# A change to a kernel

A Trainium2 kernel in Tile for eight cores. Each change is traced through the code before it is run; then its result is given, and at the end why.

## The inputs

From the reference program:

~~~python
kernel_name = 'mk_recurrent_d1_jaxref_r8_866521'
~~~

The reference program's inputs, by name, type and shape, before any split over the cores:

~~~text
L0_attn_x: bfloat16 [4, 1024, 128]
L0_attn_w_qkv: bfloat16 [384, 128]
L0_attn_b_qkv: bfloat16 [384]
L0_attn_w_lepe: bfloat16 [128, 1, 3]
L0_attn_b_lepe: bfloat16 [128]
L0_ffn_g_shared: bfloat16 [128]
L0_ffn_W1_s: bfloat16 [2, 128, 512]
L0_ffn_b1_s: bfloat16 [2, 512]
L0_ffn_W2_s: bfloat16 [2, 512, 128]
L0_ffn_b2_s: bfloat16 [2, 128]
L0_ffn_g_routed: bfloat16 [128]
L0_ffn_W1_r: bfloat16 [8, 128, 512]
L0_ffn_b1_r: bfloat16 [8, 512]
L0_ffn_W2_r: bfloat16 [8, 512, 128]
L0_ffn_b2_r: bfloat16 [8, 128]
L0_ffn_centroids: bfloat16 [128, 8]
~~~

## The kernel

This version passes the check below. Lines that stand in the diff are not repeated here, as marked.

~~~python
# ... lines 1 to 12 stand in the diff
NH = 16
NG = 4
NE = 10
SHIFT = 75.0
def input_shard_spec():
    return {"L0_attn_x": (("core_a", "core_b"), None, None)}
def _tables():
    n = np.arange(1024, dtype=np.float32)[:, None]
    div = np.exp(np.arange(0, 8, 2, dtype=np.float32) * (-np.log(10000.0) / 8)).astype(np.float32)
    ang = (n * div).astype(np.float32)
    sin, cos = np.sin(ang), np.cos(ang)
    cs = np.repeat(cos, 2, axis=1)
    sn = np.repeat(sin, 2, axis=1)
    sn[:, 0::2] *= -1.0
    tok = np.arange(128)[:, None] * 4 + np.arange(4)[None, :]
    out = np.zeros((2, 128, 194), np.float32)
    ind = np.zeros((2, 3, 512), np.float32)
    for h in range(2):
        order = np.concatenate([tok + 512 * h, tok + 512 * (1 - h)], axis=1)
        kc, ks = cs[order], sn[order]
        out[h, :, 0:64] = kc.reshape(128, 64)
        out[h, :, 64:128] = ks.reshape(128, 64)
        sc = np.float32(1.0 / np.sqrt(8.0))
        out[h, :, 128:160] = (kc[:, :4] * sc).reshape(128, 32)
        out[h, :, 160:192] = (ks[:, :4] * sc).reshape(128, 32)
        out[h, :, 192] = float(h == 1)
        out[h, :, 193] = float(h == 0)
        own = (tok + 512 * h).T.reshape(512)
        ind[h, 0] = own != 0
        ind[h, 1] = own != 1023
        ind[h, 2] = 1.0
    return out, ind
def kernel(tc, ins, outs):
    nc = tc.nc
    x = ins["L0_attn_x"]
    out = outs[0]
# ... lines 49 to 290 stand in the diff
            nc.vector.reciprocal(ss[:], ss[:])
            for t in range(NQ):
                nc.vector.max(out=m8[:, t, :], in_=sg[:, t, :])
            nc.vector.tensor_tensor(out=gate32[:], in0=sg[:], in1=m8[:, :, 1:2].to_broadcast([128, NQ, 8]), op=ALU.is_ge)
            nc.vector.tensor_tensor(out=gate32[:], in0=gate32[:], in1=sg[:], op=ALU.mult)
# ... lines 296 to 318 stand in the diff
            nc.vector.tensor_copy(wl[:], lp[:, 0:3, :])
            nc.vector.tensor_copy(vecT[:], lp[:, 3, :])
# ... lines 321 to 329 stand in the diff
                nc.tensor.matmul(lps[:, t, :], lhsT=left, rhs=wl[:, 0, :], start=True, stop=False)
                nc.tensor.matmul(lps[:, t, :], lhsT=xnT[:, t, :], rhs=wl[:, 1, :], start=False, stop=False)
# ... lines 332 to 394 stand in the diff
~~~

## The check

Each version is built for the chip and then run in the instruction-level simulator with its race detector on. The run must end, and the outputs must be finite and agree with the reference within bounds. A version can fail by a data race, a semaphore race, a deadlock, NaN or inf, wrong values, a read of memory that it has not written, or a refusal by the build. The simulator fills memory that was never written with NaN and refuses most reads of bytes that still belong to an earlier tile. Tile gives a tile its slot at its first write; tiles of one tag take their slots in the order in which the code first writes them, while other ready work may be reordered; a deadlock over slots is found when the kernel is built.

## Change 1, to the kernel above

~~~diff
--- before.py
+++ after.py
@@ -1,12 +1,13 @@
 import numpy as np
 from concourse import bass, mybir
 import concourse.masks as masks
-from concourse.bass_isa import ReduceOp
+from contextlib import ExitStack
 AF = mybir.ActivationFunctionType
 ALU = mybir.AluOpType
 AX = mybir.AxisListType
 F32 = mybir.dt.float32
 BF16 = mybir.dt.bfloat16
+I32 = mybir.dt.int32
 C = 128
 NK = 8
 NQ = 4
@@ -49,242 +50,268 @@
     tab_np, ind_np = _tables()
     tab_d = nc.inline_tensor(tab_np, name="rope_tab")
     ind_d = nc.inline_tensor(ind_np, name="lepe_ind")
+    def after(a, b):
+        tc.add_manual_dep(a.ins, b.ins.name, mybir.DependencyInfo(mybir.DependencyClass.NoSync, mybir.DependencyReason.DATA), reason="order")
     pid = nc.sync.partition_id()
     half = pid % 2
     oth = 1 - half
-    from contextlib import ExitStack
     es = ExitStack()
     with es:
         P = es.enter_context(tc.sbuf_pool(name="const", bufs=1))
         W2 = es.enter_context(tc.sbuf_pool(name="work", bufs=2))
         PP = es.enter_context(tc.sbuf_pool(name="pp", bufs=6))
         PS = es.enter_context(tc.psum_pool(name="ps", bufs=3))
-        PM = es.enter_context(tc.psum_pool(name="pm", bufs=2))
+        PA = es.enter_context(tc.psum_pool(name="pa", bufs=1))
+        def sbank(shape, dt, name):
+            return PS.tile(shape, dt, name=name, tag="s")
+        def abank(shape, dt, name):
+            return PA.tile(shape, dt, name=name, tag="a")
+        def mbank(shape, dt, name):
+            return PA.tile(shape, dt, name=name, tag="m")
         x_sb = P.tile([128, NK, C], BF16, name="x_sb")
         xf = x[0, :, :]
         nc.sync.dma_start(out=x_sb[:, 0:4, :], in_=xf[bass.ds(half * 512, 512), :].rearrange("(p t) c -> p t c", t=4))
-        wq_sb = P.tile([128, 3, C], BF16, name="wq_sb")
-        nc.scalar.dma_start(out=wq_sb[:], in_=ins["L0_attn_w_qkv"][:, :].rearrange("(s p) c -> p s c", p=128))
         nc.sync.dma_start(out=x_sb[:, 4:8, :], in_=xf[bass.ds(oth * 512, 512), :].rearrange("(p t) c -> p t c", t=4))
-        brow = P.tile([128, 384], BF16, name="brow")
-        nc.vector.memset(brow[:], 0.0)
-        nc.scalar.dma_start(out=brow[0:1, :], in_=ins["L0_attn_b_qkv"][:].unsqueeze(0))
-        tab = P.tile([128, 194], F32, name="tab")
-        nc.sync.dma_start(out=tab[:], in_=tab_d[bass.ds(half, 1), :, :].rearrange("o p f -> (o p) f"))
-        cent = P.tile([128, 8], BF16, name="cent")
-        nc.scalar.dma_start(out=cent[:], in_=ins["L0_ffn_centroids"][:, :])
-        indt = P.tile([128, 512], BF16, name="indt")
-        ind32 = P.tile([128, 512], F32, name="ind32")
-        nc.gpsimd.memset(ind32[:], 0.0)
-        nc.sync.dma_start(out=ind32[0:3, :], in_=ind_d[bass.ds(half, 1), :, :].rearrange("o p f -> (o p) f"))
-        cols = P.tile([128, 8], BF16, name="cols")
-        nc.scalar.dma_start(out=cols[:, 0:3], in_=ins["L0_attn_w_lepe"][:, 0, :])
-        nc.scalar.dma_start(out=cols[:, 3:4], in_=ins["L0_attn_b_lepe"][:].unsqueeze(1))
-        nc.scalar.dma_start(out=cols[:, 4:5], in_=ins["L0_attn_b_qkv"][256:384].unsqueeze(1))
-        nc.sync.dma_start(out=cols[:, 5:6], in_=ins["L0_ffn_g_shared"][:].unsqueeze(1))
-        nc.sync.dma_start(out=cols[:, 6:7], in_=ins["L0_ffn_g_routed"][:].unsqueeze(1))
+        vrow = P.tile([44, C], BF16, name="vrow")
+        nc.scalar.dma_start(out=vrow[0:8, :], in_=ins["L0_ffn_b1_s"][:, :].rearrange("e (k h) -> (e k) h", h=128))
+        nc.scalar.dma_start(out=vrow[8:40, :], in_=ins["L0_ffn_b1_r"][:, :].rearrange("e (k h) -> (e k) h", h=128))
+        nc.scalar.dma_start(out=vrow[40:41, :], in_=ins["L0_ffn_g_shared"][:].unsqueeze(0))
+        nc.scalar.dma_start(out=vrow[41:42, :], in_=ins["L0_ffn_g_routed"][:].unsqueeze(0))
+        nc.scalar.dma_start(out=vrow[42:43, :], in_=ins["L0_attn_b_lepe"][:].unsqueeze(0))
+        nc.scalar.dma_start(out=vrow[43:44, :], in_=ins["L0_attn_b_qkv"][256:384].unsqueeze(0))
         w1 = P.tile([128, NE, 512], BF16, name="w1")
         w2 = P.tile([128, NE, 4, C], BF16, name="w2")
         nc.sync.dma_start(out=w1[:, 0:2, :], in_=ins["L0_ffn_W1_s"][:, :, :].rearrange("e c h -> c e h"))
-        nc.sync.dma_start(out=w1[:, 2:10, :], in_=ins["L0_ffn_W1_r"][:, :, :].rearrange("e c h -> c e h"))
-        b1r = P.tile([40, C], BF16, name="b1r")
-        nc.sync.dma_start(out=b1r[0:8, :], in_=ins["L0_ffn_b1_s"][:, :].rearrange("e (k h) -> (e k) h", h=128))
-        nc.sync.dma_start(out=b1r[8:40, :], in_=ins["L0_ffn_b1_r"][:, :].rearrange("e (k h) -> (e k) h", h=128))
+        wq_sb = P.tile([128, 3, C], BF16, name="wq_sb")
+        nc.sync.dma_start(out=wq_sb[:], in_=ins["L0_attn_w_qkv"][:, :].rearrange("(s p) c -> p s c", p=128))
+        brow = P.tile([128, 256], BF16, name="brow")
+        nc.vector.memset(brow[:], 0.0)
+        nc.vector.memset(brow[0:2, :], 2.0)
+        nc.scalar.dma_start(out=brow[0:1, :], in_=ins["L0_attn_b_qkv"][0:256].unsqueeze(0))
+        tab = P.tile([128, 194], F32, name="tab")
+        nc.sync.dma_start(out=tab[:], in_=tab_d[bass.ds(half, 1), :, :].rearrange("o p f -> (o p) f"))
+        nc.sync.dma_start(out=w1[:, 2:6, :], in_=ins["L0_ffn_W1_r"][0:4, :, :].rearrange("e c h -> c e h"))
+        nc.sync.dma_start(out=w1[:, 6:10, :], in_=ins["L0_ffn_W1_r"][4:8, :, :].rearrange("e c h -> c e h"))
+        cent = P.tile([128, 8], BF16, name="cent")
+        nc.sync.dma_start(out=cent[:], in_=ins["L0_ffn_centroids"][:, :])
+        wle = P.tile([128, 3], BF16, name="wle")
+        nc.sync.dma_start(out=wle[:], in_=ins["L0_attn_w_lepe"][:, 0, :])
         nc.sync.dma_start(out=w2[:, 0:2, :, :], in_=ins["L0_ffn_W2_s"][:, :, :].rearrange("e (k h) c -> h e k c", h=128))
         nc.sync.dma_start(out=w2[:, 2:10, :, :], in_=ins["L0_ffn_W2_r"][:, :, :].rearrange("e (k h) c -> h e k c", h=128))
         b2 = P.tile([128, C], BF16, name="b2")
         nc.gpsimd.memset(b2[:], 0.0)
         nc.sync.dma_start(out=b2[0:8, :], in_=ins["L0_ffn_b2_r"][:, :])
         nc.sync.dma_start(out=b2[8:10, :], in_=ins["L0_ffn_b2_s"][:, :])
+        indt = P.tile([128, 512], BF16, name="indt")
+        ind32 = P.tile([128, 512], F32, name="ind32")
+        nc.gpsimd.memset(ind32[:], 0.0)
+        nc.sync.dma_start(out=ind32[0:3, :], in_=ind_d[bass.ds(half, 1), :, :].rearrange("o p f -> (o p) f"))
         nc.scalar.preload_act_table_set("natural_log_exp_and_others")
         ident = P.tile([128, 128], BF16, name="ident")
         masks.make_identity(nc, ident[:])
         ones0 = P.tile([128, 128], BF16, name="ones0")
         nc.vector.memset(ones0[:], 0.0)
-        nc.vector.memset(ones0[0:1, :], 1.0)
+        nc.vector.memset(ones0[0:2, :], 1.0)
+        ones = P.tile([128, 128], BF16, name="ones")
+        nc.vector.memset(ones[:], 1.0)
+        cst = P.tile([128, 2], F32, name="cst")
+        nc.vector.memset(cst[:, 0:1], -1.0)
+        nc.vector.memset(cst[:, 1:2], -0.5)
+        kaug = P.tile([128, NK, NH, 32], BF16, name="kaug")
+        qaug = P.tile([128, NQ, NH, 32], BF16, name="qaug")
+        nc.gpsimd.memset(qaug[:, :, :, 24:32], 0.0)
+        nc.gpsimd.memset(kaug[:, :, :, 24:32], 1.0)
+        vaug = P.tile([128, NK, NH, 9], BF16, name="vaug")
+        nc.gpsimd.memset(vaug[:, :, :, 8:9], 1.0)
+        eps2 = float(np.finfo(np.float32).eps)
         st = P.tile([128, NK, 6], F32, name="st")
-        for t in range(NK):
-            nc.vector.bn_stats(out=st[:, t, :], in_=x_sb[:, t, :])
         sa = P.tile([128, NK], F32, name="sa")
         sd = P.tile([128, NK], F32, name="sd")
         sv = P.tile([128, NK], F32, name="sv")
-        r1 = P.tile([128, NK], F32, name="r1")
-        nb = P.tile([128, NK], F32, name="nb")
-        nc.vector.tensor_tensor(out=sa[:], in0=st[:, :, 1], in1=st[:, :, 4], op=ALU.add)
-        nc.vector.tensor_tensor(out=sd[:], in0=st[:, :, 1], in1=st[:, :, 4], op=ALU.subtract)
-        nc.vector.tensor_tensor(out=sv[:], in0=st[:, :, 2], in1=st[:, :, 5], op=ALU.add)
-        nc.vector.tensor_tensor(out=sd[:], in0=sd[:], in1=sd[:], op=ALU.mult)
-        nc.vector.scalar_tensor_tensor(out=sv[:], in0=sd[:], scalar=32.0, in1=sv[:], op0=ALU.mult, op1=ALU.add)
-        epst = P.tile([128, 2], F32, name="epst")
-        nc.vector.memset(epst[:, 0:1], 1e-5)
-        nc.vector.memset(epst[:, 1:2], float(np.finfo(np.float32).eps))
-        lnv = P.tile([128, NK], F32, name="lnv")
-        nc.scalar.activation(lnv[:], sv[:], AF.Ln, bias=epst[:, 0:1], scale=1.0 / 128.0)
-        nc.scalar.activation(r1[:], lnv[:], AF.Exp, scale=-0.5)
-        nc.vector.scalar_tensor_tensor(out=nb[:], in0=sa[:], scalar=-0.5, in1=r1[:], op0=ALU.mult, op1=ALU.mult)
+        rs2 = P.tile([128, 3, 4], F32, name="rs2")
+        nb = P.tile([128, 3, 4], F32, name="nb")
         xn = P.tile([128, NK, C], BF16, name="xn")
+        xr = P.tile([128, NQ, C], BF16, name="xr")
+        xnT = P.tile([128, NK, C], BF16, name="xnT")
+        xrS = P.tile([128, NQ, C], BF16, name="xrS")
+        xrR = P.tile([128, NQ, C], BF16, name="xrR")
+        def stats(t0):
+            ts = slice(t0, t0 + 4)
+            for t in range(t0, t0 + 4):
+                nc.vector.bn_stats(out=st[:, t, :], in_=x_sb[:, t, :])
+            nc.vector.tensor_tensor(out=sd[:, ts], in0=st[:, ts, 1], in1=st[:, ts, 4], op=ALU.subtract)
+            nc.vector.tensor_tensor(out=sv[:, ts], in0=st[:, ts, 2], in1=st[:, ts, 5], op=ALU.add)
+            nc.vector.scalar_tensor_tensor(out=sd[:, ts], in0=sd[:, ts], scalar=32.0, in1=sd[:, ts], op0=ALU.mult, op1=ALU.mult)
+            nc.vector.tensor_tensor(out=sv[:, ts], in0=sd[:, ts], in1=sv[:, ts], op=ALU.add)
+            nc.vector.tensor_tensor(out=sa[:, ts], in0=st[:, ts, 1], in1=st[:, ts, 4], op=ALU.add)
+        lnv = P.tile([128, 3, 4], F32, name="lnv")
+        stats(0)
+        nc.vector.tensor_scalar(out=lnv[:, 0, :], in0=sv[:, 0:4], scalar1=1.0 / 128, scalar2=1e-5, op0=ALU.mult, op1=ALU.add)
+        nc.vector.tensor_scalar(out=lnv[:, 2, :], in0=sv[:, 0:4], scalar1=(1.0 + eps2) / 128, scalar2=1e-5 * eps2, op0=ALU.mult, op1=ALU.add)
+        nc.scalar.activation(lnv[:, 0::2, :], lnv[:, 0::2, :], AF.Ln)
+        act_r = nc.scalar.activation(rs2[:, 0::2, :], lnv[:, 0::2, :], AF.Exp, scale=-0.5)
+        nc.vector.scalar_tensor_tensor(out=nb[:, 0::2, :], in0=sa[:, 0:4].unsqueeze(1).to_broadcast([128, 2, 4]), scalar=-0.5, in1=rs2[:, 0::2, :], op0=ALU.mult, op1=ALU.mult)
+        for t in range(NQ):
+            nc.vector.tensor_scalar(out=xr[:, t, :], in0=x_sb[:, t, :], scalar1=rs2[:, 2, t:t + 1], scalar2=nb[:, 2, t:t + 1], op0=ALU.mult, op1=ALU.add)
+        vt_ps = mbank([128, 44], BF16, "vt_ps")
+        nc.tensor.transpose(vt_ps[:], vrow[:], ident[0:44, 0:44])
+        fcols = P.tile([128, 44], F32, name="fcols")
+        nc.vector.tensor_copy(fcols[:], vt_ps[:])
+        xr_ps = abank([128, NQ, C], BF16, "xr_ps")
+        for t in range(NQ):
+            nc.tensor.transpose(xr_ps[:, t, :], xr[:, t, :], ident[:])
+        nc.vector.tensor_scalar(out=xrS[:], in0=xr_ps[:], scalar1=fcols[:, 40:41], scalar2=None, op0=ALU.mult)
+        nc.vector.tensor_scalar(out=xrR[:], in0=xr_ps[:], scalar1=fcols[:, 41:42], scalar2=None, op0=ALU.mult)
+        hts = [P.tile([128, 4, 512], BF16, name=f"ht{e}") for e in range(NE)]
+        gelu_last = [None]
+        def up(e):
+            src = xrS if e < 2 else xrR
+            for cp in range(2):
+                hp = sbank([128, 2, 512], F32, "hp")
+                for j in range(2):
+                    c = 2 * cp + j
+                    nc.tensor.matmul(hp[:, j, :], lhsT=w1[:, e, 128 * c:128 * c + 128], rhs=src[:].rearrange("p t c -> p (t c)"), start=True, stop=True)
+                    gelu_last[0] = nc.scalar.activation(hts[e][:, c, :], hp[:, j, :], AF.Gelu, bias=fcols[:, 4 * e + c:4 * e + c + 1])
+        up(0)
+        stats(4)
+        nc.vector.tensor_scalar(out=lnv[:, 1, :], in0=sv[:, 4:8], scalar1=1.0 / 128, scalar2=1e-5, op0=ALU.mult, op1=ALU.add)
+        nc.gpsimd.tensor_tensor(out=rs2[:, 1, :], in0=lnv[:, 1, :], in1=cst[:, 1:2].to_broadcast([128, 4]), op=ALU.pow)
+        nc.vector.scalar_tensor_tensor(out=nb[:, 1, :], in0=sa[:, 4:8], scalar=-0.5, in1=rs2[:, 1, :], op0=ALU.mult, op1=ALU.mult)
         for t in range(NK):
-            nc.vector.tensor_scalar(out=xn[:, t, :], in0=x_sb[:, t, :], scalar1=r1[:, t:t + 1], scalar2=nb[:, t:t + 1], op0=ALU.mult, op1=ALU.add)
-        xnT = P.tile([128, NK, C], BF16, name="xnT")
-        xt_ps = PM.tile([128, NK, C], BF16, name="xt_ps", tag="m")
+            nc.vector.tensor_scalar(out=xn[:, t, :], in0=x_sb[:, t, :], scalar1=rs2[:, t // 4, t % 4:t % 4 + 1], scalar2=nb[:, t // 4, t % 4:t % 4 + 1], op0=ALU.mult, op1=ALU.add)
+        wT = P.tile([128, 384], BF16, name="wT")
+        wt_ps = mbank([128, 3, C], BF16, "wt_ps")
+        for s in range(3):
+            nc.tensor.transpose(wt_ps[:, s, :], wq_sb[:, s, :], ident[:])
+        nc.vector.tensor_copy(wT[:], wt_ps[:].rearrange("p s c -> p (s c)"))
+        xt_ps = abank([128, NK, C], BF16, "xt_ps")
         for t in range(NK):
             nc.tensor.transpose(xt_ps[:, t, :], xn[:, t, :], ident[:])
-        nc.vector.tensor_copy(xnT[:, 0:4, :], xt_ps[:, 0:4, :])
-        nc.scalar.copy(xnT[:, 4:8, :], xt_ps[:, 4:8, :])
-        wT = P.tile([128, 384], BF16, name="wT")
-        wt_ps = PM.tile([128, NK, C], BF16, name="wt_ps", tag="m")
-        for s in range(3):
-            nc.tensor.transpose(wt_ps[:, s, :], wq_sb[:, s, :], ident[:])
-        nc.scalar.copy(wT[:], wt_ps[:, 0:3, :].rearrange("p s c -> p (s c)"))
-        k_ps = PS.tile([128, NK, C], F32, name="k_ps", tag="s")
-        q_ps = PS.tile([128, NQ, C], F32, name="q_ps", tag="s")
-        v_ps = PS.tile([128, NK, C], F32, name="v_ps", tag="s")
+        nc.vector.tensor_copy(xnT[:], xt_ps[:])
+        k_ps = sbank([128, NK, C], F32, "k_ps")
         for b in range(2):
             nc.tensor.matmul(k_ps[:, 4 * b:4 * b + 4, :], lhsT=ones0[:], rhs=brow[:, 128:256].unsqueeze(1).to_broadcast([128, 4, 128]), start=True, stop=False, skip_group_check=True)
             for t in range(4 * b, 4 * b + 4):
                 nc.tensor.matmul(k_ps[:, t, :], lhsT=xnT[:, t, :], rhs=wT[:, 128:256], start=False, stop=True, skip_group_check=True)
+        phk = P.tile([128, NK, NH, 8], F32, name="phk")
+        phq = P.tile([128, NQ, NH, 8], F32, name="phq")
+        def elu(ps, ph, nt):
+            e = P.tile([128, nt, C], F32, name=f"e{nt}")
+            nc.scalar.activation(e[:], ps, AF.Tanh, bias=cst[:, 0:1], scale=0.5)
+            nc.vector.tensor_scalar(out=e[:], in0=e[:], scalar1=0.0, scalar2=1.0, op0=ALU.min, op1=ALU.subtract)
+            nc.vector.reciprocal(e[:], e[:])
+            nc.vector.scalar_tensor_tensor(out=ph[:].rearrange("p t h d -> p t (h d)"), in0=e[:], scalar=-2.0, in1=ps, op0=ALU.mult, op1=ALU.max)
+        elu(k_ps[:], phk, NK)
+        up(1)
+        q_ps = sbank([128, NQ, C], F32, "q_ps")
         nc.tensor.matmul(q_ps[:], lhsT=ones0[:], rhs=brow[:, 0:128].unsqueeze(1).to_broadcast([128, 4, 128]), start=True, stop=False, skip_group_check=True)
         for t in range(NQ):
             nc.tensor.matmul(q_ps[:, t, :], lhsT=xnT[:, t, :], rhs=wT[:, 0:128], start=False, stop=True, skip_group_check=True)
+        elu(q_ps[:], phq, NQ)
+        up(2)
+        v_ps = sbank([128, NK, C], F32, "v_ps")
         for t in range(NK):
             nc.tensor.matmul(v_ps[:, t, :], lhsT=xnT[:, t, :], rhs=wT[:, 256:384], start=True, stop=True)
-        phk = P.tile([128, NK, C], F32, name="phk")
-        phq = P.tile([128, NQ, C], F32, name="phq")
-        ek = P.tile([128, NK, C], F32, name="ek")
-        eq = P.tile([128, NQ, C], F32, name="eq")
-        kaug = [P.tile([128, NK, 4, 32], BF16, name=f"kaug{i}") for i in range(2)]
-        qaug = [P.tile([128, NQ, 4, 32], BF16, name=f"qaug{i}") for i in range(2)]
-        for i in range(2):
-            nc.gpsimd.memset(kaug[i][:], 0.0)
-            nc.gpsimd.memset(kaug[i][:, :, :, 24:25], 1.0)
-            nc.gpsimd.memset(qaug[i][:], 0.0)
-        vaug = P.tile([128, NK, NH, 9], BF16, name="vaug")
-        nc.gpsimd.memset(vaug[:, :, :, 8:9], 1.0)
-        def hs(g):
-            return slice(32 * g, 32 * g + 32)
-        def elu(g0, g1):
-            s = slice(32 * g0, 32 * g1)
-            nc.scalar.activation(ek[:, :, s], k_ps[:, :, s], AF.Exp)
-            nc.scalar.activation(eq[:, :, s], q_ps[:, :, s], AF.Exp)
-            nc.vector.tensor_scalar_min(ek[:, :, s], ek[:, :, s], 1.0)
-            nc.vector.tensor_scalar_min(eq[:, :, s], eq[:, :, s], 1.0)
-            nc.vector.scalar_tensor_tensor(out=phk[:, :, s], in0=k_ps[:, :, s], scalar=1.0, in1=ek[:, :, s], op0=ALU.add, op1=ALU.max)
-            nc.vector.scalar_tensor_tensor(out=phq[:, :, s], in0=q_ps[:, :, s], scalar=1.0, in1=eq[:, :, s], op0=ALU.add, op1=ALU.max)
-        def rope(ph, nt, tco, aug, is_q, g):
-            s = hs(g)
-            src = ph[:, :, s]
-            t1 = W2.tile([128, nt, 4, 8], F32, name=f"t1_{nt}")
-            t2 = W2.tile([128, nt, 4, 8], F32, name=f"t2_{nt}")
-            src4 = src.rearrange("p t (h d) -> p t h d", d=8)
-            ct = tab[:, tco:tco + nt * 8].rearrange("p (t d) -> p t d", d=8).unsqueeze(2).to_broadcast([128, nt, 4, 8])
+        for b in range(2):
+            nc.vector.tensor_copy(vaug[:, 4 * b:4 * b + 4, :, 0:8], v_ps[:, 4 * b:4 * b + 4, :].rearrange("p t (h d) -> p t h d", d=8))
+        def rope(ph, nt, tco, aug, is_q):
+            t2 = P.tile([128, nt, NH, 8], F32, name=f"t2_{nt}")
+            ct = tab[:, tco:tco + nt * 8].rearrange("p (t d) -> p t d", d=8).unsqueeze(2).to_broadcast([128, nt, NH, 8])
             so = tco + nt * 8
-            stt = tab[:, so:so + nt * 8].rearrange("p (t d) -> p t d", d=8).unsqueeze(2).to_broadcast([128, nt, 4, 8])
-            nc.vector.tensor_tensor(out=t1[:], in0=src4, in1=ct, op=ALU.mult)
+            stt = tab[:, so:so + nt * 8].rearrange("p (t d) -> p t d", d=8).unsqueeze(2).to_broadcast([128, nt, NH, 8])
+            nc.vector.tensor_scalar(out=ph[:], in0=ph[:], scalar1=1.0, scalar2=None, op0=ALU.subtract)
             for par in range(2):
-                nc.gpsimd.tensor_tensor(out=t2[:, :, :, par::2], in0=src4[:, :, :, 1 - par::2], in1=stt[:, :, :, par::2], op=ALU.mult)
-            nc.vector.tensor_tensor(out=t1[:], in0=t1[:], in1=t2[:], op=ALU.add)
+                nc.gpsimd.tensor_tensor(out=t2[:, :, :, par::2], in0=ph[:, :, :, 1 - par::2], in1=stt[:, :, :, par::2], op=ALU.mult)
+            nc.vector.tensor_tensor(out=ph[:], in0=ph[:], in1=ct, op=ALU.mult)
+            nc.vector.tensor_tensor(out=ph[:], in0=ph[:], in1=t2[:], op=ALU.add)
             ho = (0, 8) if is_q else (0, 16)
             lo = 16 if is_q else 8
-            nc.vector.tensor_copy(aug[:, :, :, ho[0]:ho[0] + 8], t1[:])
-            nc.gpsimd.tensor_copy(aug[:, :, :, ho[1]:ho[1] + 8], t1[:])
-            nc.vector.tensor_tensor(out=aug[:, :, :, lo:lo + 8], in0=t1[:], in1=aug[:, :, :, 0:8], op=ALU.subtract)
-        kT, qT = {}, {}
-        def prep(g):
-            s = hs(g)
-            ka, qa = kaug[g % 2], qaug[g % 2]
-            sqk = W2.tile([128, NK, 4, 8], F32, name="sqk")
-            sqq = W2.tile([128, NQ, 4, 8], F32, name="sqq")
-            nc.scalar.activation(sqk[:], phk[:, :, s].rearrange("p t (h d) -> p t h d", d=8), AF.Square)
-            nc.scalar.activation(sqq[:], phq[:, :, s].rearrange("p t (h d) -> p t h d", d=8), AF.Square)
-            nk = W2.tile([128, NK, 4], F32, name="nk")
-            nq = W2.tile([128, NQ, 4], F32, name="nq")
-            nc.vector.tensor_reduce(out=nk[:], in_=sqk[:], axis=AX.X, op=ALU.add)
-            mk = W2.tile([128, 4], F32, name="mk")
-            nc.vector.tensor_reduce(out=mk[:], in_=nk[:].rearrange("p t h -> p h t"), axis=AX.X, op=ALU.max)
-            mka = W2.tile([128, 4], F32, name="mka")
-            nc.gpsimd.partition_all_reduce(mka[:], mk[:], 128, ReduceOp.max)
-            nc.vector.tensor_reduce(out=nq[:], in_=sqq[:], axis=AX.X, op=ALU.add)
-            rope(phk, NK, 0, ka, False, g)
-            rope(phq, NQ, 128, qa, True, g)
-            nc.vector.tensor_tensor(out=nq[:], in0=nq[:], in1=mka[:].unsqueeze(1).to_broadcast([128, NQ, 4]), op=ALU.mult)
-            nc.scalar.activation(nq[:], nq[:], AF.Ln, scale=0.125)
-            nc.scalar.activation(nq[:], nq[:], AF.Exp, scale=0.5)
-            nc.vector.tensor_scalar(out=qa[:, :, :, 24], in0=nq[:], scalar1=-1.0, scalar2=SHIFT, op0=ALU.mult, op1=ALU.add)
-            kt = W2.tile([128, NK, C], BF16, name="kt")
-            qt = W2.tile([128, NQ, C], BF16, name="qt")
-            ktp = PM.tile([128, NK, C], BF16, name="ktp", tag="m")
+            nc.vector.tensor_copy(aug[:, :, :, ho[0]:ho[0] + 8], ph[:])
+            nc.vector.tensor_tensor(out=aug[:, :, :, lo:lo + 8], in0=ph[:], in1=aug[:, :, :, 0:8], op=ALU.subtract)
+            nc.gpsimd.tensor_copy(aug[:, :, :, ho[1]:ho[1] + 8], aug[:, :, :, 0:8])
+            nc.gpsimd.tensor_tensor(out=t2[:], in0=ph[:], in1=ph[:], op=ALU.mult)
+            n2 = P.tile([128, nt, NH], F32, name=f"n2_{nt}")
+            nc.vector.tensor_reduce(out=n2[:], in_=t2[:], axis=AX.X, op=ALU.add)
+            return n2
+        nk = rope(phk, NK, 0, kaug, False)
+        up(3)
+        nq = rope(phq, NQ, 128, qaug, True)
+        up(4)
+        mk = P.tile([128, NH], F32, name="mk")
+        nc.vector.tensor_reduce(out=mk[:], in_=nk[:].rearrange("p t h -> p h t"), axis=AX.X, op=ALU.max)
+        mkb = P.tile([128, NH], BF16, name="mkb")
+        nc.vector.tensor_scalar(out=mkb[:], in0=mk[:], scalar1=1.01, scalar2=None, op0=ALU.mult)
+        mk_ps = mbank([16, 128], BF16, "mk_ps")
+        nc.tensor.transpose(mk_ps[:], mkb[:], ident[:])
+        mkx = P.tile([16, 1], F32, name="mkx")
+        nc.vector.tensor_reduce(out=mkx[:], in_=mk_ps[:], axis=AX.X, op=ALU.max)
+        mkd = P.tile([16, NH], BF16, name="mkd")
+        nc.vector.tensor_scalar(out=mkd[:], in0=ident[0:16, 0:16], scalar1=mkx[:], scalar2=None, op0=ALU.mult)
+        mb_ps = mbank([128, NH], F32, "mb_ps")
+        nc.tensor.matmul(mb_ps[:], lhsT=ones[0:16, :], rhs=mkd[:], start=True, stop=True)
+        z = P.tile([128, NQ, NH], F32, name="z")
+        y0 = P.tile([128, NQ, NH], F32, name="y0")
+        yi = P.tile([128, NQ, NH], F32, name="yi")
+        nc.vector.tensor_tensor(out=z[:], in0=nq[:], in1=mb_ps[:].unsqueeze(1).to_broadcast([128, NQ, NH]), op=ALU.mult)
+        nc.vector.tensor_scalar(out=y0[:].bitcast(I32), in0=z[:].bitcast(I32), scalar1=0.5, scalar2=float(0x1FBD1DF5), op0=ALU.mult, op1=ALU.add)
+        for _ in range(2):
+            nc.vector.reciprocal(yi[:], y0[:])
+            nc.vector.tensor_tensor(out=yi[:], in0=yi[:], in1=z[:], op=ALU.mult)
+            nc.vector.tensor_tensor(out=y0[:], in0=y0[:], in1=yi[:], op=ALU.add)
+            nc.vector.tensor_scalar(out=y0[:], in0=y0[:], scalar1=0.5, scalar2=None, op0=ALU.mult)
+        nc.vector.tensor_scalar(out=qaug[:, :, :, 24], in0=y0[:], scalar1=-1.0, scalar2=SHIFT, op0=ALU.mult, op1=ALU.add)
+        kT, qT = [], []
+        def trans(g):
+            hsl = slice(4 * g, 4 * g + 4)
+            kt = P.tile([128, NK, C], BF16, name=f"kt{g}")
+            qt = P.tile([128, NQ, C], BF16, name=f"qt{g}")
+            ktp = abank([128, NK, C], BF16, "ktp")
             for t in range(NK):
-                nc.tensor.transpose(ktp[:, t, :], ka[:, t, :, :].rearrange("p h d -> p (h d)"), ident[:])
+                nc.tensor.transpose(ktp[:, t, :], kaug[:, t, hsl, :].rearrange("p h d -> p (h d)"), ident[:])
             nc.vector.tensor_copy(kt[:], ktp[:])
-            qtp = PM.tile([128, NK, C], BF16, name="qtp", tag="m")
-            for t in range(NQ):
-                nc.tensor.transpose(qtp[:, t, :], qa[:, t, :, :].rearrange("p h d -> p (h d)"), ident[:])
-            nc.vector.tensor_copy(qt[:], qtp[:, 0:NQ, :])
-            kT[g], qT[g] = kt, qt
-        elu(0, 1)
-        prep(0)
-        elu(1, 4)
-        nc.vector.tensor_copy(vaug[:, 0:4, :, 0:8], v_ps[:, 0:4, :].rearrange("p t (h d) -> p t h d", d=8))
-        nc.vector.tensor_copy(vaug[:, 4:8, :, 0:8], v_ps[:, 4:8, :].rearrange("p t (h d) -> p t h d", d=8))
-        att = P.tile([128, NQ, NH, 8], F32, name="att")
-        def attend(g):
-            av = PM.tile([128, NQ, 4, 9], F32, name="av", tag="m")
-            first = True
-            for kc in range(NK):
-                for hp in range(2):
-                    s = PS.tile([128, 2, 512], F32, name="s", tag="s")
-                    for j in range(2):
-                        h = 2 * hp + j
-                        nc.tensor.matmul(s[:, j, :], lhsT=kT[g][32 * h:32 * h + 25, kc, :], rhs=qT[g][32 * h:32 * h + 25, :, :].rearrange("p t c -> p (t c)"), start=True, stop=True)
-                    p = PP.tile([128, 2, 512], BF16, name="p")
-                    nc.scalar.activation(p[:], s[:], AF.Exp)
-                    for j in range(2):
-                        h = 2 * hp + j
-                        for t in range(NQ):
-                            nc.tensor.matmul(av[:, t, h, :], lhsT=p[:, j, 128 * t:128 * t + 128], rhs=vaug[:, kc, 4 * g + h, :], start=first, stop=(kc == NK - 1), skip_group_check=True)
-                            first = False
-            rs = W2.tile([128, NQ, 4], F32, name="rs")
-            nc.vector.reciprocal(rs[:], av[:, :, :, 8])
-            nc.vector.tensor_tensor(out=att[:, :, 4 * g:4 * g + 4, :], in0=av[:, :, :, 0:8], in1=rs[:].unsqueeze(3).to_broadcast([128, NQ, 4, 8]), op=ALU.mult)
+            qtp = mbank([128, NQ, C], BF16, "qtp")
+            for t in range(NQ):
+                nc.tensor.transpose(qtp[:, t, :], qaug[:, t, hsl, :].rearrange("p h d -> p (h d)"), ident[:])
+            nc.vector.tensor_copy(qt[:], qtp[:])
+            kT.append(kt)
+            qT.append(qt)
+        trans(0)
+        for e in range(5, 8):
+            up(e)
+        trans(1)
+        up(8)
+        trans(2)
+        up(9)
+        trans(3)
         gate = P.tile([128, NQ, 16], BF16, name="gate")
         gate32 = P.tile([128, NQ, 8], F32, name="gate32")
-        xrT = P.tile([128, NQ, C], BF16, name="xrT")
         xh = P.tile([128, NQ, C], F32, name="xh")
-        b1t = P.tile([128, 40], F32, name="b1t")
         wl = P.tile([128, 3, C], BF16, name="wl")
         vecT = P.tile([128, C], BF16, name="vecT")
-        fcols = P.tile([128, 8], F32, name="fcols")
         lep = P.tile([128, NQ, C], F32, name="lep")
         facc = P.tile([128, NQ, C], F32, name="facc")
         sh3 = P.tile([128, 2, C], BF16, name="sh3")
-        def ffn_prep():
-            nc.vector.tensor_copy(fcols[:, 0:7], cols[:, 0:7])
+        gT = P.tile([128, NQ, C], BF16, name="gT")
+        exp_first = []
+        def router():
             xl = P.tile([128, NQ, C], BF16, name="xl")
-            xr = P.tile([128, NQ, C], BF16, name="xr")
-            z = P.tile([128, NQ], F32, name="z")
-            nc.vector.tensor_tensor(out=z[:], in0=r1[:, 0:4], in1=r1[:, 0:4], op=ALU.mult)
-            nc.vector.scalar_tensor_tensor(out=z[:], in0=z[:], scalar=1.0 / 128.0, in1=sv[:, 0:4], op0=ALU.mult, op1=ALU.mult)
-            nc.scalar.activation(z[:], z[:], AF.Ln, bias=epst[:, 1:2])
-            nc.scalar.activation(z[:], z[:], AF.Exp, scale=-0.5)
-            for t in range(NQ):
-                nc.vector.tensor_scalar(out=xh[:, t, :], in0=x_sb[:, t, :], scalar1=r1[:, t:t + 1], scalar2=nb[:, t:t + 1], op0=ALU.mult, op1=ALU.add)
-                nc.vector.tensor_scalar(out=xr[:, t, :], in0=xh[:, t, :], scalar1=z[:, t:t + 1], scalar2=None, op0=ALU.mult)
-            nc.vector.tensor_tensor(out=xl[:], in0=xh[:], in1=xn[:, 0:4, :], op=ALU.subtract)
-            tp = PM.tile([128, NK, C], BF16, name="tp", tag="m")
-            for t in range(NQ):
-                nc.tensor.transpose(tp[:, t, :], xr[:, t, :], ident[:])
-                nc.tensor.transpose(tp[:, 4 + t, :], xl[:, t, :], ident[:])
-            nc.vector.tensor_copy(xrT[:], tp[:, 0:4, :])
+            for t in range(NQ):
+                nc.gpsimd.tensor_scalar(out=xh[:, t, :], in0=x_sb[:, t, :], scalar1=rs2[:, 0, t:t + 1], scalar2=nb[:, 0, t:t + 1], op0=ALU.mult, op1=ALU.add)
+            nc.gpsimd.tensor_tensor(out=xl[:], in0=xh[:], in1=xn[:, 0:4, :], op=ALU.subtract)
+            tp = mbank([128, NQ, C], BF16, "tp")
+            for t in range(NQ):
+                nc.tensor.transpose(tp[:, t, :], xl[:, t, :], ident[:])
             xlT = P.tile([128, NQ, C], BF16, name="xlT")
-            nc.vector.tensor_copy(xlT[:], tp[:, 4:8, :])
-            lg = PM.tile([128, NQ, 8], F32, name="lg", tag="m")
+            nc.vector.tensor_copy(xlT[:], tp[:])
+            lg = mbank([128, NQ, 8], F32, "lg")
             for t in range(NQ):
                 nc.tensor.matmul(lg[:, t, :], lhsT=xnT[:, t, :], rhs=cent[:], start=True, stop=False)
                 nc.tensor.matmul(lg[:, t, :], lhsT=xlT[:, t, :], rhs=cent[:], start=False, stop=True)
             sg = P.tile([128, NQ, 8], F32, name="sg")
             m8 = P.tile([128, NQ, 8], F32, name="m8")
             ss = P.tile([128, NQ], F32, name="ss")
-            nc.scalar.activation(sg[:], lg[:], AF.Exp, scale=-1.0)
+            i = nc.scalar.activation(sg[:], lg[:], AF.Exp, scale=-1.0)
+            after(i, gelu_last[0])
             nc.vector.tensor_scalar_add(sg[:], sg[:], 1.0)
             nc.vector.reciprocal(sg[:], sg[:])
             nc.vector.tensor_reduce(out=ss[:], in_=sg[:], axis=AX.X, op=ALU.add)
@@ -296,23 +323,52 @@
             nc.vector.tensor_tensor(out=gate32[:], in0=gate32[:], in1=ss[:].unsqueeze(2).to_broadcast([128, NQ, 8]), op=ALU.mult)
             nc.gpsimd.memset(gate[:], 1.0)
             nc.vector.tensor_copy(gate[:, :, 0:8], gate32[:])
-            bp = PM.tile([128, 40], BF16, name="bp", tag="m")
-            nc.tensor.transpose(bp[:], b1r[:], ident[0:40, 0:40])
-            nc.vector.tensor_copy(b1t[:], bp[:])
-            nc.vector.tensor_scalar(out=w1[:, 0:2, :], in0=w1[:, 0:2, :], scalar1=fcols[:, 5:6], scalar2=None, op0=ALU.mult)
-            nc.vector.tensor_scalar(out=w1[:, 2:10, :], in0=w1[:, 2:10, :], scalar1=fcols[:, 6:7], scalar2=None, op0=ALU.mult)
+            nc.gpsimd.memset(gT[:], 0.0)
+            gp = mbank([16, NQ, C], BF16, "gp")
+            for t in range(NQ):
+                nc.tensor.transpose(gp[:, t, :], gate[:, t, :], ident[:])
+            nc.vector.tensor_copy(gT[0:16, :, :], gp[:])
+        def shared():
+            ysh = mbank([128, NQ, C], F32, "ysh")
+            for t in range(NQ):
+                nc.tensor.matmul(ysh[:, t, :], lhsT=gT[:, t, :], rhs=b2[:], start=True, stop=False)
+                for e in range(2):
+                    for c in range(4):
+                        nc.tensor.matmul(ysh[:, t, :], lhsT=hts[e][:, c, 128 * t:128 * t + 128], rhs=w2[:, e, c, :], start=False, stop=(e == 1 and c == 3))
+            nc.vector.tensor_tensor(out=facc[:], in0=ysh[:], in1=xh[:], op=ALU.add)
+        def down(e):
+            def f():
+                ht = hts[2 + e]
+                y = mbank([128, NQ, C], F32, "y")
+                for t in range(NQ):
+                    for c in range(4):
+                        nc.tensor.matmul(y[:, t, :], lhsT=ht[:, c, 128 * t:128 * t + 128], rhs=w2[:, 2 + e, c, :], start=(c == 0), stop=(c == 3))
+                for t in range(NQ):
+                    nc.vector.scalar_tensor_tensor(out=facc[:, t, :], in0=y[:, t, :], scalar=gate32[:, t, e:e + 1], in1=facc[:, t, :], op0=ALU.mult, op1=ALU.add)
+            return f
+        def silu():
+            sl = P.tile([128, NQ, C], F32, name="sl")
+            nc.scalar.activation(sl[:], facc[:], AF.Exp, scale=-1.0)
+            nc.vector.tensor_scalar_add(sl[:], sl[:], 1.0)
+            nc.vector.reciprocal(sl[:], sl[:])
+            nc.vector.tensor_tensor(out=facc[:], in0=facc[:], in1=sl[:], op=ALU.mult)
+            nc.vector.tensor_tensor(out=lep[:], in0=lep[:], in1=facc[:], op=ALU.mult)
+            nc.vector.tensor_tensor(out=lep[:], in0=lep[:], in1=x_sb[:, 0:4, :], op=ALU.add)
         def lepe():
+            wlf = P.tile([128, 3], F32, name="wlf")
+            nc.vector.tensor_copy(wlf[:], wle[:])
+            bl, bv = fcols[:, 42:43], fcols[:, 43:44]
             wv = P.tile([128, 3, C], BF16, name="wv")
             for d in range(3):
-                nc.vector.tensor_scalar(out=wv[:, d, :], in0=wq_sb[:, 2, :], scalar1=fcols[:, d:d + 1], scalar2=None, op0=ALU.mult)
+                nc.vector.tensor_scalar(out=wv[:, d, :], in0=wq_sb[:, 2, :], scalar1=wlf[:, d:d + 1], scalar2=None, op0=ALU.mult)
             vec = P.tile([128, C], BF16, name="vec")
             nc.gpsimd.memset(vec[:], 0.0)
-            nc.vector.tensor_tensor(out=vec[:, 0:1], in0=fcols[:, 4:5], in1=fcols[:, 0:1], op=ALU.mult)
-            nc.vector.tensor_tensor(out=vec[:, 1:2], in0=fcols[:, 4:5], in1=fcols[:, 2:3], op=ALU.mult)
+            nc.vector.tensor_tensor(out=vec[:, 0:1], in0=bv, in1=wlf[:, 0:1], op=ALU.mult)
+            nc.vector.tensor_tensor(out=vec[:, 1:2], in0=bv, in1=wlf[:, 2:3], op=ALU.mult)
             tmp = P.tile([128, 1], F32, name="lt")
-            nc.vector.scalar_tensor_tensor(out=tmp[:], in0=fcols[:, 1:2], scalar=1.0, in1=fcols[:, 4:5], op0=ALU.add, op1=ALU.mult)
-            nc.vector.tensor_tensor(out=vec[:, 2:3], in0=tmp[:], in1=fcols[:, 3:4], op=ALU.add)
-            lp = PM.tile([128, 4, C], BF16, name="lp", tag="m")
+            nc.vector.scalar_tensor_tensor(out=tmp[:], in0=wlf[:, 1:2], scalar=1.0, in1=bv, op0=ALU.add, op1=ALU.mult)
+            nc.vector.tensor_tensor(out=vec[:, 2:3], in0=tmp[:], in1=bl, op=ALU.add)
+            lp = mbank([128, 4, C], BF16, "lp")
             for d in range(3):
                 nc.tensor.transpose(lp[:, d, :], wv[:, d, :], ident[:])
             nc.tensor.transpose(lp[:, 3, :], vec[:], ident[:])
@@ -321,9 +377,9 @@
             nc.vector.tensor_copy(indt[:], ind32[:])
             nc.gpsimd.tensor_copy(sh3[:, 0, 1:128], xnT[:, 3, 0:127])
             nc.gpsimd.tensor_copy(sh3[:, 1, 0:127], xnT[:, 0, 1:128])
-            nc.vector.tensor_tensor(out=sh3[:, 0, 0:1], in0=xnT[:, 7, 127:128], in1=tab[:, 192:193], op=ALU.mult)
-            nc.vector.tensor_tensor(out=sh3[:, 1, 127:128], in0=xnT[:, 4, 0:1], in1=tab[:, 193:194], op=ALU.mult)
-            lps = PM.tile([128, NQ, C], F32, name="lps", tag="m")
+            nc.gpsimd.tensor_tensor(out=sh3[:, 0, 0:1], in0=xnT[:, 7, 127:128], in1=tab[:, 192:193], op=ALU.mult)
+            nc.gpsimd.tensor_tensor(out=sh3[:, 1, 127:128], in0=xnT[:, 4, 0:1], in1=tab[:, 193:194], op=ALU.mult)
+            lps = mbank([128, NQ, C], F32, "lps")
             for t in range(NQ):
                 left = sh3[:, 0, :] if t == 0 else xnT[:, t - 1, :]
                 right = sh3[:, 1, :] if t == 3 else xnT[:, t + 1, :]
@@ -332,63 +388,41 @@
                 nc.tensor.matmul(lps[:, t, :], lhsT=right, rhs=wl[:, 2, :], start=False, stop=False)
                 nc.tensor.matmul(lps[:, t, :], lhsT=indt[:, 128 * t:128 * t + 128], rhs=vecT[:], start=False, stop=True)
             nc.vector.tensor_copy(lep[:], lps[:])
-        def ffn():
-            hts = {}
-            def up(e):
-                ht = W2.tile([128, 4, 512], BF16, name="ht", bufs=3)
-                for cp in range(2):
-                    hp = PS.tile([128, 2, 512], F32, name="hp", tag="s")
-                    for j in range(2):
-                        c = 2 * cp + j
-                        nc.tensor.matmul(hp[:, j, :], lhsT=w1[:, e, 128 * c:128 * c + 128], rhs=xrT[:].rearrange("p t c -> p (t c)"), start=True, stop=True)
-                        nc.scalar.activation(ht[:, c, :], hp[:, j, :], AF.Gelu, bias=b1t[:, 4 * e + c:4 * e + c + 1])
-                return ht
-            gT = P.tile([128, NQ, C], BF16, name="gT")
-            nc.gpsimd.memset(gT[:], 0.0)
-            gp = PM.tile([16, NQ, C], BF16, name="gp", tag="m")
-            for t in range(NQ):
-                nc.tensor.transpose(gp[:, t, :], gate[:, t, :], ident[:])
-            nc.vector.tensor_copy(gT[0:16, :, :], gp[:])
-            hts[0] = up(0)
-            hts[1] = up(1)
-            ysh = PM.tile([128, NQ, C], F32, name="ysh", tag="m")
-            for t in range(NQ):
-                nc.tensor.matmul(ysh[:, t, :], lhsT=gT[:, t, :], rhs=b2[:], start=True, stop=False)
-                for e in range(2):
-                    for c in range(4):
-                        nc.tensor.matmul(ysh[:, t, :], lhsT=hts[e][:, c, 128 * t:128 * t + 128], rhs=w2[:, e, c, :], start=False, stop=(e == 1 and c == 3))
-            nc.vector.tensor_tensor(out=facc[:], in0=ysh[:], in1=xh[:], op=ALU.add)
-            for e in range(8):
-                ht = up(2 + e)
-                y = PM.tile([128, NQ, C], F32, name="y", tag="m")
-                for t in range(NQ):
-                    for c in range(4):
-                        nc.tensor.matmul(y[:, t, :], lhsT=ht[:, c, 128 * t:128 * t + 128], rhs=w2[:, 2 + e, c, :], start=(c == 0), stop=(c == 3))
-                for t in range(NQ):
-                    nc.vector.scalar_tensor_tensor(out=facc[:, t, :], in0=y[:, t, :], scalar=gate32[:, t, e:e + 1], in1=facc[:, t, :], op0=ALU.mult, op1=ALU.add)
-            sl = P.tile([128, NQ, C], F32, name="sl")
-            nc.scalar.activation(sl[:], facc[:], AF.Exp, scale=-1.0)
-            nc.vector.tensor_scalar_add(sl[:], sl[:], 1.0)
-            nc.vector.reciprocal(sl[:], sl[:])
-            nc.vector.tensor_tensor(out=facc[:], in0=facc[:], in1=sl[:], op=ALU.mult)
-        attend(0)
-        ffn_prep()
-        lepe()
-        prep(1)
-        attend(1)
-        ffn()
-        prep(2)
-        attend(2)
-        prep(3)
-        attend(3)
-        mine = P.tile([128, NQ * C], BF16, name="mine")
-        every = P.tile([128, 8, NQ * C], BF16, name="every")
-        a2 = att[:].rearrange("p t h d -> p t (h d)")
-        nc.vector.tensor_tensor(out=a2, in0=a2, in1=lep[:], op=ALU.add)
-        nc.vector.tensor_tensor(out=a2, in0=a2, in1=facc[:], op=ALU.mult)
-        nc.vector.tensor_tensor(out=mine[:].rearrange("p (t c) -> p t c", c=C), in0=a2, in1=x_sb[:, 0:4, :], op=ALU.add)
-        with tc.collective(replica_groups=[list(range(8))], shared_outs=[every[:]], sems=1) as cc:
-            (recv,) = cc.sems
-            cc.remote_dma_broadcast_einops(every[:], mine[:], remote_sem=recv, repeat="R p f -> S p R f")
-            cc.wait_inc(recv, 16, acquire=[every[:]])
-        nc.sync.dma_start(out=out[:, :, :].rearrange("b s c -> (b s) c").rearrange("(r p t) c -> p r (t c)", r=8, t=4), in_=every[:])
+        side = {1: router, 3: shared, 5: down(0), 7: down(1), 9: down(2), 11: down(3), 13: down(4), 15: down(5), 17: down(6), 19: down(7), 20: lepe, 22: silu}
+        ov = out[:, :, :].rearrange("b s c -> (b s) c").rearrange("(r p t) c -> p r t c", r=8, t=4)
+        unit = 0
+        for ph in range(2):
+            mine = P.tile([128, 2 * C], BF16, name=f"mine{ph}")
+            every = P.tile([128, 8, 2 * C], BF16, name=f"every{ph}")
+            tl = slice(2 * ph, 2 * ph + 2)
+            for g in range(NG):
+                av = abank([128, 2, 4, 9], F32, "av")
+                first = True
+                for kc in range(NK):
+                    s = sbank([128, 4, 256], F32, "s")
+                    for h in (0, 2, 1, 3):
+                        nc.tensor.matmul(s[:, h, :], lhsT=kT[g][32 * h:32 * h + 25, kc, :], rhs=qT[g][32 * h:32 * h + 25, tl, :].rearrange("p t c -> p (t c)"), start=True, stop=True)
+                    p = PP.tile([128, 4, 256], BF16, name="p")
+                    i = nc.scalar.activation(p[:], s[:], AF.Exp)
+                    if unit == 0:
+                        after(i, gelu_last[0])
+                    for h in range(4):
+                        for t in range(2):
+                            nc.tensor.matmul(av[:, t, h, :], lhsT=p[:, h, 128 * t:128 * t + 128], rhs=vaug[:, kc, 4 * g + h, :], start=first, stop=(kc == NK - 1), skip_group_check=True)
+                            first = False
+                    if unit in side:
+                        side[unit]()
+                    unit += 1
+                rs = W2.tile([128, 2, 4], F32, name="rs")
+                nc.vector.reciprocal(rs[:], av[:, :, :, 8])
+                a1 = W2.tile([128, 2, 4, 8], F32, name="a1")
+                nc.vector.tensor_tensor(out=a1[:], in0=av[:, :, :, 0:8], in1=rs[:].unsqueeze(3).to_broadcast([128, 2, 4, 8]), op=ALU.mult)
+                cs = slice(32 * g, 32 * g + 32)
+                a1f = a1[:].rearrange("p t h d -> p t (h d)")
+                nc.vector.tensor_tensor(out=a1f, in0=a1f, in1=facc[:, tl, cs], op=ALU.mult)
+                nc.vector.tensor_tensor(out=mine[:].rearrange("p (t c) -> p t c", c=C)[:, :, cs], in0=a1f, in1=lep[:, tl, cs], op=ALU.add)
+            with tc.collective(replica_groups=[list(range(8))], shared_outs=[every[:]], sems=1) as cc:
+                (recv,) = cc.sems
+                cc.remote_dma_broadcast_einops(every[:], mine[:], remote_sem=recv, repeat="R p f -> S p R f")
+                cc.wait_inc(recv, 16, acquire=[every[:]])
+            nc.sync.dma_start(out=ov[:, :, tl, :], in_=every[:].rearrange("p r (t c) -> p r t c", c=C))
~~~

### Trace

1. Diff in order.
- Imports: `ReduceOp` is dropped; `ExitStack` and `I32` are added.
- Pools: `PM` (bufs 2) becomes `PA` (bufs 1) with tags "a" and "m"; `PS` keeps tag "s" with 3 buffers.
- Loads: small vectors go to `vrow` [44,128]; `brow` is 256 wide with a row of 2.0; new `ones`, `cst`, and single `kaug`/`qaug`.
- Norm: split into `stats(0)` and `stats(4)`, with `rs2`/`nb` [128,3,4].
- FFN up-projection is moved early into ten `hts` tiles; `xrS`/`xrR` replace the scaling of `w1`.
- ELU by Tanh, full-width rope, max by transposes, square root by int bitcast.
- Attention runs in two halves `ph`, with 256 query columns per unit; FFN, LePE and silu pieces come from a `side` table.
- The epilogue now writes `mine{ph}` inside the g loop; there are two collectives and two output DMAs.

2. PSUM space. Tag "s": the largest tiles are `hp` [128,2,512] F32, `k_ps` and `v_ps` [128,8,128] F32 and `s` [128,4,256] F32, each 4096 B, two banks. 3 × 2 = 6 banks. Tag "a": `xt_ps` and `ktp` are 8×128×2 = 2048 B, one bank; `av` is 2·4·9·4 = 288 B. Tag "m": `ysh`, `y` and `lps` are 4·128·4 = 2048 B, one bank. The total is 8 banks, which fits exactly.

3. Can the single-slot tags deadlock? Tag "m" begins `vt_ps`, `wt_ps`, `mk_ps`, `mb_ps`, `qtp`. Each is read before the next is first written: `mb_ps` by the `z` multiply before `trans(0)`, `mk_ps` by `mkx` before `mb_ps`. Tag "a": `xr_ps`, `xt_ps`, four `ktp`, then `av`. `av` stays live over 8 units, but the side functions use only `mbank`. No cycle is seen.

4. Does the ELU value survive the added 2.0? `brow[0:2]` is set to 2.0 and row 0 is then overwritten by the bias; `ones0[0:2]` is 1. So k_ps = k+2. Tanh(0.5·(k+2) − 1) = tanh(k/2). With min 0 and minus 1, then −2/e: for k<0 this is 2/(1−tanh(k/2)) = 1+exp(k); for k≥0 it is 2. Max with k+2 gives k+2 for k≥0, and 1+exp(k) otherwise. Rope subtracts 1, leaving elu+1. This closes.

5. `fcols` indices. `vrow` rows 0–7 are b1_s, 8–39 b1_r, 40 g_shared, 41 g_routed, 42 b_lepe, 43 the v bias. The Gelu bias column 4e+c runs 0 (e=0,c=0) to 39 (e=9,c=3). `xrS` uses 40, `xrR` 41, `bl` 42, `bv` 43. All 44 rows are loaded before the transpose, so the mapping holds.

6. Engine legality. The new GpSimd operations work on SBUF: `pow` on `lnv`, the `t2` products, `xh`, `xl`, `sh3`. None names a PSUM tile, which the Trainium skill's PSUM page forbids for that engine. The bf16 writes to PSUM are transposes only. The VectorE operations take at most one PSUM tensor each. Nothing is refused here on the printed lines.

7. Augmented columns. `qaug[...,24:32]` is zero, then column 24 is set; `kaug[...,24:32]` is 1.0. Rope fills 0–7, 8–15 and 16–23 on each side. The matmul reads rows 32h to 32h+25, all written.

8. Gelu/Exp ordering. `after(i, gelu_last[0])` is placed at unit 0 and on the router's Exp; `up(9)` comes before both, so `gelu_last` is the last Gelu. The edge points forward and makes no cycle.

9. The unit counter. `unit = 0` stands before the `ph` loop, and `unit += 1` is inside `for kc in range(NK)`. First trip: ph=0, g=0, units 0–7. g=1 has 8–15, g=2 has 16–23, g=3 has 24–31; ph=1 has 32–63. The side table: router 1, shared 3, down(0) 5, down(1) 7, down(2) 9, ... down(7) 19, `lepe` 20, `silu` 22. So `lepe` and `silu` are issued during g=2 of ph=0.

10. Who reads `lep` and `facc`, and when? After the kc loop of every g comes `nc.vector.tensor_tensor(out=a1f, in0=a1f, in1=facc[:, tl, cs], op=ALU.mult)`, then `... in0=a1f, in1=lep[:, tl, cs], op=ALU.add)`. For ph=0, g=0 this is traced after unit 7 and before unit 8. Has anything written `lep` by then? Its only writers are `nc.vector.tensor_copy(lep[:], lps[:])` in `lepe` (unit 20) and the two updates in `silu` (unit 22). The tile is created by `lep = P.tile([128, NQ, C], F32, name="lep")` with no memset. So the read at g=0 precedes every write in code order.

11. Could Tile hold that read back until unit 20? Dependencies are taken from the access history, in traced order: a read followed by a later write makes the write wait for the read, not the reverse. No `after` edge links the epilogue to `lepe`. The tile therefore has no written bytes, and not even a slot from a first write, when the read is met. The same occurs at g=1, after unit 15. At g=2, after unit 23, both are final, and so are all later groups.

12. `facc` at the same place. After unit 7 it holds `ysh + xh` from `shared` plus down(0) and down(1), without six experts and without silu. Columns 0–63 of tokens t=0,1 would be wrong even if `lep` were defined. This is a second fault on the same output columns, and it is met only as a value.

13. Remaining places, briefly. `mine0` and `every0` have their own names in a one-buffer pool, and `mine1`/`every1` likewise, so the halves do not share bytes. Each collective has its own `recv`, and `acquire` covers `every` before the output DMA. No fault is seen.

14. Weighing. The read of `lep` in the ph=0, g=0 epilogue lies on every schedule and comes before any output comparison. Unwritten SBUF would also carry NaN into `mine0`, but the uninitialised read comes first. The partial `facc` ranks behind it. The forecast is a read of memory that was never written.

Verdict before the run: it reads memory that it has not written, or goes out of bounds (chance of passing: 3 in 100).

### Result

The version failed with a data race.

~~~text
concourse.bass_interp.WorkerRaceCondition: Worker process crashed during simulation: 1 (exit code 1), 2 (exit code 1), 3 (exit code 1), 4 (exit code 1), 5 (exit code 1), 6 (exit code 1), 7 (exit code 1), 8 (exit code 1)
Worker 1 raised bass_rust.PsumBankConflict: PSUM bank conflict (core 0): PE WRITE(s_529) and the earlier PE WRITE(s_529) both use PSUM bank 2, partitions 0-31, and nothing orders them: the earlier instruction is PE instruction #244 and engine PE is only synchronized with PE instructions through #234. PSUM collision: two Tensor Engine matmuls from different row tiles (stationary operands at SBUF partitions 0 and 32, tiling mode 32x128) write the same PSUM bank quadrant (partitions 0-127 and 0-127) without ordering. The PE array runs different row tiles of one tiling mode concurrently; on trn2 t [cut]
Prior Instruction I-530 :  PE Matmult out=[dt.float32@s_529_set:[[1024, 128], [1, 256]]] in=[dt.bfloat16@qt0_396_set:[[512, 25], [1, 256]], dt.bfloat16@kt0_395_set:[[1024, 25], [1, 128]]] start_tensor_calc=True stop_tensor_calc=True tile_size=(32, 128) tile_position=(0, 0) ldweights=False  layer=timed_kernel
Current Instruction I-532 :  PE Matmult out=[dt.float32@s_529_set+256:[[1024, 128], [1, 256]]] in=[dt.bfloat16@qt0_396_set+16384:[[512, 25], [1, 256]], dt.bfloat16@kt0_395_set+32768:[[1024, 25], [1, 128]]] start_tensor_calc=True stop_tensor_calc=True tile_size=(32, 128) tile_position=(32, 0) ldweights=False  layer=timed_kernel
Prior Instruction Traceback:
File "kernel.py", line 404, in kernel
nc.tensor.matmul(s[:, h, :], lhsT=kT[g][32 * h:32 * h + 25, kc, :], rhs=qT[g][32 * h:32 * h + 25, tl, :].rearrange("p t c -> p (t c)"), start=True, stop=True)
Current Instruction Traceback:
File 
~~~

## Trying a fix

The message names two PE writes to s_529 in bank 2: I-530 at tile_position (0, 0), I-532 at (32, 0) and offset 256. A head fills 256 × 4 = 1024 bytes, so `s[:, 0, :]` and `s[:, 1, :]` share a 2048-byte bank. The change's order `(0, 2, 1, 3)` only puts head 2 between them; PE is synchronised through #234, not #244. Heads 2 and 3 repeat the slip. The message is cut after "on trn2 t". Each bank needs one row tile: a unit of two heads and two key blocks supplies that, without more banks or waits. Separately, steps 10 and 12 hold: the epilogues after units 7 and 15 precede `lepe` and `silu`, so combining must follow those two.

~~~diff
--- before.py
+++ after.py
@@ -396,18 +396,22 @@
             every = P.tile([128, 8, 2 * C], BF16, name=f"every{ph}")
             tl = slice(2 * ph, 2 * ph + 2)
+            att = P.tile([128, 2, NH, 8], F32, name=f"att{ph}")
             for g in range(NG):
                 av = abank([128, 2, 4, 9], F32, "av")
                 first = True
-                for kc in range(NK):
+                for u in range(NK):
+                    kb, hb = 2 * (u // 2), 2 * (u % 2)
                     s = sbank([128, 4, 256], F32, "s")
-                    for h in (0, 2, 1, 3):
-                        nc.tensor.matmul(s[:, h, :], lhsT=kT[g][32 * h:32 * h + 25, kc, :], rhs=qT[g][32 * h:32 * h + 25, tl, :].rearrange("p t c -> p (t c)"), start=True, stop=True)
+                    for q in (0, 2, 1, 3):
+                        h, kc = hb + q // 2, kb + q % 2
+                        nc.tensor.matmul(s[:, q, :], lhsT=kT[g][32 * h:32 * h + 25, kc, :], rhs=qT[g][32 * h:32 * h + 25, tl, :].rearrange("p t c -> p (t c)"), start=True, stop=True)
                     p = PP.tile([128, 4, 256], BF16, name="p")
                     i = nc.scalar.activation(p[:], s[:], AF.Exp)
                     if unit == 0:
                         after(i, gelu_last[0])
-                    for h in range(4):
+                    for q in range(4):
+                        h, kc = hb + q // 2, kb + q % 2
                         for t in range(2):
-                            nc.tensor.matmul(av[:, t, h, :], lhsT=p[:, h, 128 * t:128 * t + 128], rhs=vaug[:, kc, 4 * g + h, :], start=first, stop=(kc == NK - 1), skip_group_check=True)
+                            nc.tensor.matmul(av[:, t, h, :], lhsT=p[:, q, 128 * t:128 * t + 128], rhs=vaug[:, kc, 4 * g + h, :], start=first, stop=(kc == NK - 1), skip_group_check=True)
                             first = False
                     if unit in side:
@@ -416,10 +420,8 @@
                 rs = W2.tile([128, 2, 4], F32, name="rs")
                 nc.vector.reciprocal(rs[:], av[:, :, :, 8])
-                a1 = W2.tile([128, 2, 4, 8], F32, name="a1")
-                nc.vector.tensor_tensor(out=a1[:], in0=av[:, :, :, 0:8], in1=rs[:].unsqueeze(3).to_broadcast([128, 2, 4, 8]), op=ALU.mult)
-                cs = slice(32 * g, 32 * g + 32)
-                a1f = a1[:].rearrange("p t h d -> p t (h d)")
-                nc.vector.tensor_tensor(out=a1f, in0=a1f, in1=facc[:, tl, cs], op=ALU.mult)
-                nc.vector.tensor_tensor(out=mine[:].rearrange("p (t c) -> p t c", c=C)[:, :, cs], in0=a1f, in1=lep[:, tl, cs], op=ALU.add)
+                nc.vector.tensor_tensor(out=att[:, :, 4 * g:4 * g + 4, :], in0=av[:, :, :, 0:8], in1=rs[:].unsqueeze(3).to_broadcast([128, 2, 4, 8]), op=ALU.mult)
+            a1f = att[:].rearrange("p t h d -> p t (h d)")
+            nc.vector.tensor_tensor(out=a1f, in0=a1f, in1=facc[:, tl, :], op=ALU.mult)
+            nc.vector.tensor_tensor(out=mine[:].rearrange("p (t c) -> p t c", c=C), in0=a1f, in1=lep[:, tl, :], op=ALU.add)
             with tc.collective(replica_groups=[list(range(8))], shared_outs=[every[:]], sems=1) as cc:
                 (recv,) = cc.sems
~~~

Each bank of `s` now belongs to one head and so to one row tile, whose writes keep queue order. Every pair of head and key block still occurs once, in eight units per g, and PSUM stays at eight banks. `att0` and `att1` take 1024 bytes each per partition, against 512 for the dropped `a1` buffers. The combination after unit 31 reads finished `lep` and `facc`. Later code, such as the two collectives, has not run yet and remains the main risk. Chance of passing: 77 in 100.

The patched version passed the check.

The pass confirms that one row tile per bank of `s` ends the conflict, though the patched version was not run on a chip. The patch cures the fault at all four heads, with no added wait. The late combination passed only together with it, so neither hunk is proven alone. Given up are the per-group products with `facc` and `lep`, which could overlap later groups; in the second half they were already final.

## Why change 1 failed

The deciding rule is in the message and on the Trainium skill's PSUM page: different row tiles may not write one bank at the same time, and software must synchronise them. Tile gives two TensorE writes queue order only. Before the change, `s[:, j, :]` of `[128, 2, 512]` gave each head a whole bank. A chip would be harmed: the page measured error 1004 at four or more columns per matmul, and these have 256.

The epilogue's rule is separate: a later write waits for an earlier read, so a read traced before its tile's writers cannot receive their values.

The trace in hindsight. Step 2 counted `s` only as "4096 B, two banks" and step 7 checked only that rows 32h to 32h+25 are written. No step divided the tile by head against 2 KiB banks, nor noted that `lhsT` at partition 32h makes each head a row tile.

Steps 9 to 12 read the epilogue correctly, and the patched version moves the products with `facc` and `lep` behind the g loop. The first run shows the bank conflict came first; the `lep` read itself was never run. Step 14 ranked that read only against the NaN and the partial `facc`, so its forecast was wrong: the first unit's score matmuls precede the first epilogue.

Step 5's "All 44 rows" and step 3's slot order stand.

To carry over. When a score tile is reshaped under row-tiled matmuls, divide each slice's bytes by the 2 KiB bank and check that no two row tiles (start partitions 32h) write the same 32-partition quadrant of one bank without ordering; here every output covers all four quadrants.
